# A change to a kernel

A Trainium2 kernel in Tile for eight cores. Each change is traced through the code before it is run; then its result is given, and at the end why.

## The inputs

From the reference program:

~~~python
kernel_name = 'mk_seq_postln_d1_jaxref_r4_52b46f'
~~~

The reference program's inputs, by name, type and shape, before any split over the cores:

~~~text
L0_attn_x: bfloat16 [4, 2048, 256]
L0_attn_Wq: bfloat16 [256, 256]
L0_attn_bq: bfloat16 [256]
L0_attn_Wk: bfloat16 [256, 64]
L0_attn_bk: bfloat16 [64]
L0_attn_Wv: bfloat16 [256, 64]
L0_attn_bv: bfloat16 [64]
L0_attn_Wo: bfloat16 [256, 256]
L0_attn_bo: bfloat16 [256]
L0_ffn_gate_w: bfloat16 [32, 256]
L0_ffn_e_bias: bfloat16 [32]
L0_ffn_up_w: bfloat16 [32, 128, 256]
L0_ffn_down_w: bfloat16 [32, 256, 128]
L0_ffn_shared_up_w: bfloat16 [512, 256]
L0_ffn_shared_down_w: bfloat16 [256, 512]
~~~

## The kernel

This version passes the check below.

~~~python
import numpy as np
import ml_dtypes
from concourse import mybir
import concourse.bass as bass
BF = mybir.dt.bfloat16
F = mybir.dt.float32
A = mybir.AluOpType
ACT = mybir.ActivationFunctionType
AX = mybir.AxisListType
PSUM = bass.MemoryType.PSUM
NB = 8
UNITS = [[0, 1], [2, 3], [4, 5], [6], [7]]
def input_shard_spec():
    return {"L0_attn_x": (("core_a", "core_b"), None, None)}
def _tables():
    bf = ml_dtypes.bfloat16
    r = np.arange(128)
    d = r % 16
    freq = np.exp(-((2.0 * (d // 2)) / 16.0) * np.log(10000.0))
    pos = np.arange(2048)
    ang = freq[:, None] * pos[None, :]
    cos, sin = np.cos(ang), np.sin(ang)
    ck = cos.astype(bf)
    sk = sin.astype(bf)
    csq = np.zeros((2, 128, 1024))
    mask = np.zeros((2, 128, 64))
    for p in range(2):
        posq = np.arange(1024) * 2 + p
        low = (r % 32) < 16
        csq[p] = np.where(low[:, None], cos[:, posq], sin[:, posq])
        mask[p] = (r[:, None] <= (2 * np.arange(64) + p)[None, :])
    return ck, sk, csq.astype(bf), mask.astype(bf), np.eye(128).astype(bf)
def kernel(tc, ins, outs):
    nc = tc.nc
    out = outs[0]
    x = ins["L0_attn_x"]
    ck_d, sk_d, csq_d, mask_d, id_d = [
        nc.inline_tensor(t, name=n) for t, n in zip(_tables(), ["ropeck", "ropesk", "ropecsq", "cmask", "ident"])]
    par = nc.partition_id() % 2
    from contextlib import ExitStack
    with ExitStack() as es:
        P = lambda name, bufs, **k: es.enter_context(tc.tile_pool(name=name, bufs=bufs, **k))
        cp = P("const", 1)
        wk = P("work", 2)
        pp = P("pexp", 18)
        sm = P("small", 3)
        crp = P("crep", 6)
        hp = P("hid", 3)
        evp = P("ev", 2)
        psS = P("psS", 5, space=PSUM)
        psO = P("psO", 1, space=PSUM)
        psH = P("psH", 1, space=PSUM)
        psY = P("psY", 1, space=PSUM)
        dr = P("dram", 1, space=bass.MemoryType.DRAM)
        nc.scalar.preload_act_table_set("natural_log_exp_and_others")
        xT = cp.tile([128, 2, 2048], BF, name="xT")
        wq = cp.tile([128, 3, 256], BF, name="wq")
        wkv = cp.tile([128, 3, 64], BF, name="wkv")
        wv = cp.tile([128, 2, 64], BF, name="wv")
        ck = cp.tile([128, 2048], BF, name="ck")
        sk = cp.tile([128, 2048], BF, name="sk")
        csq = cp.tile([128, 1024], BF, name="csq")
        mask = cp.tile([128, 64], BF, name="mask")
        ident = cp.tile([128, 128], BF, name="ident")
        bvr = cp.tile([128, 64], BF, name="bvr")
        ebr = cp.tile([128, 32], BF, name="ebr")
        xr = cp.tile([128, NB, 256], BF, name="xr")
        wop = cp.tile([128, 4, 256], BF, name="wop")
        va = cp.tile([128, 16, 4, 32], BF, name="va")
        def load_x(a, b):
            nc.sync.dma_start_transpose(out=xT[:, :, a:b], in_=x[0, a:b, :])
        def load_rope(a, b):
            nc.sync.dma_start(ck[:, a:b], ck_d[:, a:b])
            nc.sync.dma_start(sk[:, a:b], sk_d[:, a:b])
        nc.vector.memset(wq[:, 2, :], 0.0)
        nc.vector.memset(wkv[:, 2, :], 0.0)
        nc.scalar.dma_start(wkv[:, 0:2, :], ins["L0_attn_Wk"].rearrange("(c p) n -> p c n", p=128))
        nc.scalar.dma_start(wkv[0:1, 2, :], ins["L0_attn_bk"][None, :])
        nc.scalar.dma_start(wq[:, 0:2, :], ins["L0_attn_Wq"].rearrange("(c p) n -> p c n", p=128))
        nc.scalar.dma_start(wq[0:1, 2, :], ins["L0_attn_bq"][None, :])
        nc.scalar.dma_start(wv[:], ins["L0_attn_Wv"].rearrange("(c p) n -> p c n", p=128))
        load_x(0, 512)
        load_rope(0, 512)
        nc.gpsimd.dma_start(csq[:, 0:512], csq_d[bass.ds(par, 1), :, 0:512].rearrange("o p n -> (o p) n"))
        nc.gpsimd.dma_start(mask[:], mask_d[bass.ds(par, 1), :, :].rearrange("o p n -> (o p) n"))
        nc.gpsimd.memset(va[:, 0:8], 1.0)
        nc.gpsimd.dma_start(bvr[:], ins["L0_attn_bv"][:].partition_broadcast(128))
        load_x(512, 1024)
        load_rope(512, 1024)
        load_x(1024, 2048)
        load_rope(1024, 2048)
        nc.gpsimd.dma_start(csq[:, 512:1024], csq_d[bass.ds(par, 1), :, 512:1024].rearrange("o p n -> (o p) n"))
        nc.gpsimd.dma_start(
            xr[:], x[0].rearrange("(j i q) c -> i j q c", j=NB, q=2)[:, :, bass.ds(par, 1), :].rearrange("i j o c -> i j (o c)"))
        nc.gpsimd.dma_start(ebr[:], ins["L0_ffn_e_bias"][:].partition_broadcast(128))
        nc.gpsimd.memset(wop[:], 0.0)
        nc.gpsimd.memset(va[:, 8:16], 1.0)
        nc.sync.dma_start(ident[:], id_d[:, :])
        wo = ins["L0_attn_Wo"].rearrange("(g hh d) c -> g d hh c", g=4, hh=4)
        for g in range(4):
            nc.sync.dma_start(wop[32 * g:32 * g + 16, :, :], wo[g])
        nc.sync.dma_start(wop[16:17, 0, :], ins["L0_attn_bo"][:][None, :])
        gT = cp.tile([128, 2, 32], BF, name="gT")
        nc.sync.dma_start_transpose(out=gT[:], in_=ins["L0_ffn_gate_w"][:, :])
        upT = cp.tile([128, 2, 4096], BF, name="upT")
        dnT = cp.tile([128, 32, 256], BF, name="dnT")
        suT = cp.tile([128, 2, 512], BF, name="suT")
        sdT = cp.tile([128, 4, 256], BF, name="sdT")
        nc.sync.dma_start_transpose(out=suT[:], in_=ins["L0_ffn_shared_up_w"][:, :])
        nc.sync.dma_start_transpose(out=sdT[:], in_=ins["L0_ffn_shared_down_w"][:, :])
        nc.sync.dma_start_transpose(out=upT[:], in_=ins["L0_ffn_up_w"].rearrange("e i h -> (e i) h"))
        nc.sync.dma_start_transpose(out=dnT[:].rearrange("p e h -> p (e h)"), in_=ins["L0_ffn_down_w"].rearrange("e h i -> (e h) i"))
        eps_t = cp.tile([128, 1], F, name="eps_t")
        nc.vector.memset(eps_t[:], 1e-5)
        wqp = cp.tile([128, 3, 4, 4, 32], BF, name="wqp")
        wka = cp.tile([128, 3, 4, 32], BF, name="wka")
        wkb = cp.tile([128, 3, 4, 32], BF, name="wkb")
        ks = wkv[:].rearrange("p c (g d) -> p c g d", g=4)
        kp = wkv[:].rearrange("p c (g d two) -> p c g d two", g=4, two=2)
        for rep in range(2):
            nc.vector.tensor_copy(wka[:, :, :, rep * 16:rep * 16 + 16], ks)
            dst = wkb[:, :, :, rep * 16:rep * 16 + 16].rearrange("p c g (d two) -> p c g d two", two=2)
            nc.vector.tensor_scalar_mul(dst[:, :, :, :, 0], kp[:, :, :, :, 1], -1.0)
            nc.vector.tensor_copy(dst[:, :, :, :, 1], kp[:, :, :, :, 0])
        for c in range(3):
            qs = wq[:, c, :].rearrange("p (g hh d) -> p hh g d", g=4, hh=4)
            qp = wq[:, c, :].rearrange("p (g hh d two) -> p hh g d two", g=4, hh=4, two=2)
            dst = wqp[:, c, :, :, 16:32].rearrange("p hh g (d two) -> p hh g d two", two=2)
            nc.scalar.copy(wqp[:, c, :, :, 0:16], qs)
            nc.scalar.mul(dst[:, :, :, :, 0], qp[:, :, :, :, 1], -1.0)
            (nc.gpsimd if c < 2 else nc.vector).tensor_copy(dst[:, :, :, :, 1], qp[:, :, :, :, 0])
        bps = psS.tile([128, 512], F, name="bps", tag="S")
        one = cp.tile([1, 1], BF, name="one")
        nc.vector.memset(one[:], 1.0)
        rows = [wqp[0:1, 2, hh].rearrange("p g d -> p (g d)") for hh in range(4)] + \
               [wka[0:1, 2].rearrange("p g d -> p (g d)"), wkb[0:1, 2].rearrange("p g d -> p (g d)")]
        for n, row in enumerate(rows):
            nc.tensor.matmul(bps[:, n:n + 1], lhsT=row, rhs=one[:], start=True, stop=True)
        bcol = cp.tile([128, 6], F, name="bcol")
        nc.vector.tensor_copy(bcol[:], bps[:, 0:6])
        xqT = cp.tile([128, 2, 1024], BF, name="xqT")
        xT4 = xT[:].rearrange("p c (t q) -> p c t q", q=2)
        def own_rows(a, b, eng):
            for c in range(2):
                eng.tensor_copy(xqT[:, c, a:b], xT4[:, c, a:b, bass.ds(par, 1)].rearrange("p t o -> p (t o)"))
        own_rows(0, 256, nc.vector)
        kT = cp.tile([128, 2048], BF, name="kT")
        qT = cp.tile([128, NB, 4, 128], BF, name="qT")
        flip = [0]
        def scratch(shape, dt, early):
            if early:
                return psS.tile(shape, dt, name="scr", tag="S")
            flip[0] ^= 1
            return psH.tile(shape, dt, name="scrh", tag="H") if flip[0] else psY.tile(shape, dt, name="scry", tag="Y")
        def emit_k(a, b, early=False):
            n, sl = b - a, slice(a, b)
            ka = wk.tile([128, 512], F, name="ka")
            kb = wk.tile([128, 512], F, name="kb")
            for w, dst, tab, col in ((wka, ka, ck, 4), (wkb, kb, sk, 5)):
                pa = scratch([128, 512], F, early)
                for c in range(2):
                    nc.tensor.matmul(pa[:, 0:n], lhsT=w[:, c].rearrange("p g d -> p (g d)"), rhs=xT[:, c, sl], start=c == 0, stop=c == 1)
                nc.vector.scalar_tensor_tensor(dst[:, 0:n], in0=pa[:, 0:n], scalar=bcol[:, col:col + 1], in1=tab[:, sl], op0=A.add, op1=A.mult)
            nc.vector.tensor_tensor(kT[:, sl], ka[:, 0:n], kb[:, 0:n], op=A.add)
        def emit_v(a, b, early=False):
            pv = scratch([128, 4, 64], F, early)
            n = (b - a) // 128
            for k in range(n):
                s0 = a + k * 128
                for c in range(2):
                    nc.tensor.matmul(pv[:, k, :], lhsT=xT[:, c, s0:s0 + 128], rhs=wv[:, c, :], start=c == 0, stop=c == 1)
            nc.vector.tensor_tensor(va[:, a // 128:b // 128, :, 0:16], pv[:, 0:n, :].rearrange("p k (g d) -> p k g d", g=4),
                                    bvr[:].rearrange("p (g d) -> p g d", g=4).unsqueeze(1).broadcast_to([128, n, 4, 16]), op=A.add)
        def emit_q(j, hh, early=False):
            pq = scratch([128, 512], F, early)
            for c in range(2):
                nc.tensor.matmul(pq[:, 0:256], lhsT=wqp[:, c, hh].rearrange("p g d -> p (g d)"), rhs=xqT[:, c, j * 128:j * 128 + 256],
                                 start=c == 0, stop=c == 1)
            nc.vector.scalar_tensor_tensor(
                qT[:, j:j + 2, hh, :], in0=pq[:, 0:256].rearrange("p (j t) -> p j t", j=2), scalar=bcol[:, hh:hh + 1],
                in1=csq[:, j * 128:j * 128 + 256].rearrange("p (j t) -> p j t", j=2), op0=A.add, op1=A.mult)
        an = [cp.tile([128, 16, 32], BF, name=f"an{k}") for k in range(2)]
        for t in an:
            nc.gpsimd.memset(t[:], 1.0)
        x1 = cp.tile([128, NB, 256], F, name="x1")
        x1T = cp.tile([128, NB, 2, 128], BF, name="x1T")
        def layer_norm(src, dst, dst2=None):
            st = sm.tile([128, 6], F, name="st")
            mv = sm.tile([128, 2], F, name="mv")
            ls = sm.tile([128, 1], F, name="ls")
            rs = sm.tile([128, 1], F, name="rs")
            nc.vector.bn_stats(st[:], src)
            nc.vector.bn_aggr(mv[:], st[:])
            nc.scalar.activation(ls[:], mv[:, 1:2], ACT.Ln, bias=eps_t[:, 0:1])
            nc.scalar.activation(rs[:], ls[:], ACT.Exp, scale=-0.5)
            nc.vector.tensor_scalar(dst, src, mv[:, 0:1], rs[:, 0:1], op0=A.subtract, op1=A.mult)
            if dst2 is not None:
                nc.gpsimd.tensor_scalar(dst2, src, mv[:, 0:1], rs[:, 0:1], op0=A.subtract, op1=A.mult)
        def qk(j, sb):
            last = sb == 2 * j + 1
            t0 = 64 if last else 0
            n = 128 - t0
            Ss = []
            for g in range(4):
                S = psS.tile([128, 512], F, name="S")
                nc.tensor.matmul(S[:, 0:4 * n].rearrange("p (h t) -> p h t", h=4), lhsT=kT[32 * g:32 * g + 32, sb * 128:(sb + 1) * 128],
                                 rhs=qT[32 * g:32 * g + 32, j, :, t0:128], start=True, stop=True, tile_position=(32 * g, 0))
                Ss.append(S)
            Ps = []
            for g in range(4):
                Pt = pp.tile([128, 512], BF, name="Pt")
                nc.scalar.activation(Pt[:, 0:4 * n], Ss[g][:, 0:4 * n], ACT.Exp, scale=0.25)
                if sb >= 2 * j:
                    v = Pt[:, 0:4 * n].rearrange("p (h t) -> p h t", h=4)[:, :, 0:64]
                    nc.vector.tensor_tensor(v, v, mask[:].unsqueeze(1).broadcast_to([128, 4, 64]), op=A.mult)
                Ps.append(Pt)
            return Ps
        st = {}
        def order(j):
            return [2 * j, 2 * j + 1] + list(range(2 * j))
        def pv(j, sb, Ps):
            first, last = sb == order(j)[0], sb == order(j)[-1]
            if first:
                st["O", j] = psO.tile([128, 512], F, name="O")
            O = st["O", j]
            t0 = 64 if sb == 2 * j + 1 else 0
            n = 128 - t0
            for g in range(4):
                nc.tensor.matmul(O[32 * g:32 * g + 32, :].rearrange("p (h t) -> p h t", h=4)[:, :, t0:128],
                                 lhsT=va[:, sb, g, :], rhs=Ps[g][:, 0:4 * n].rearrange("p (h t) -> p h t", h=4),
                                 start=first, stop=last, tile_position=(0, 32 * g), skip_group_check=True)
            if last:
                ot = wk.tile([128, 16, 32], F, name="ot")
                nc.vector.transpose(ot[:].rearrange("p b r -> p (b r)"), O[:])
                rc = sm.tile([128, 16], F, name="rc")
                nc.vector.reciprocal(rc[:], ot[:, :, 16])
                a = an[j % 2]
                nc.vector.tensor_tensor(a[:, :, 0:16], ot[:, :, 0:16], rc[:].unsqueeze(2).broadcast_to([128, 16, 16]), op=A.mult)
                aT = wk.tile([128, 512], BF, name="aT")
                nc.vector.transpose(aT[:], a[:].rearrange("p b r -> p (b r)"))
                st["aT", j] = aT
        def proj(j):
            aT = st["aT", j]
            po = psH.tile([128, 512], F, name="po", tag="H")
            for hh in range(4):
                nc.tensor.matmul(po[:, 0:256], lhsT=aT[:, hh * 128:(hh + 1) * 128], rhs=wop[:, hh, :], start=hh == 0, stop=hh == 3)
            r1 = wk.tile([128, 256], F, name="r1")
            nc.vector.tensor_tensor(r1[:], po[:, 0:256], xr[:, j, :], op=A.add)
            x1b = wk.tile([128, 256], BF, name="x1b")
            layer_norm(r1[:], x1b[:], x1[:, j, :])
            st["x1b", j] = x1b
        def flipx(j):
            x1b = st["x1b", j]
            pt = psH.tile([128, 2, 128], BF, name="pt", tag="H")
            for c in range(2):
                nc.tensor.transpose(pt[:, c, :], x1b[:, c * 128:(c + 1) * 128], ident[:])
            nc.vector.tensor_copy(x1T[:, j], pt[:])
        def route1(js):
            n = len(js)
            lg = psH.tile([128, 2, 32], F, name="lg", tag="H")
            for k, j in enumerate(js):
                for c in range(2):
                    nc.tensor.matmul(lg[:, k, :], lhsT=x1T[:, j, c, :], rhs=gT[:, c, :], start=c == 0, stop=c == 1)
            sg = sm.tile([128, n, 32], F, name="sg")
            nc.scalar.activation(sg[:], lg[:, 0:n, :], ACT.Exp, scale=-1.0)
            nc.vector.tensor_scalar_add(sg[:], sg[:], 1.0)
            nc.vector.reciprocal(sg[:], sg[:])
            sc = sm.tile([128, n, 32], F, name="sc")
            nc.vector.tensor_tensor(sc[:], sg[:], ebr[:].unsqueeze(1).broadcast_to([128, n, 32]), op=A.add)
            pr = sc[:].rearrange("p n (m two) -> p (n m) two", two=2)
            mx = sm.tile([128, n * 16], F, name="mx")
            ad = sm.tile([128, n * 16], F, name="ad")
            nc.vector.tensor_tensor(mx[:], pr[:, :, 0], pr[:, :, 1], op=A.max)
            nc.vector.tensor_tensor(ad[:], pr[:, :, 0], pr[:, :, 1], op=A.add)
            mx2 = mx[:].rearrange("p (m two) -> p m two", two=2)
            ad2 = ad[:].rearrange("p (m two) -> p m two", two=2)
            gs = sm.tile([128, n, 12], F, name="gs")
            g2 = sm.tile([128, n, 8], F, name="g2")
            gr = sm.tile([128, n, 12], F, name="gr")
            nc.gpsimd.memset(gs[:, :, 8:12], 1e30)
            v3 = lambda ap: ap.rearrange("p (n g) -> p n g", n=n)
            nc.vector.tensor_tensor(gs[:, :, 0:8], v3(mx2[:, :, 0]), v3(mx2[:, :, 1]), op=A.add)
            nc.vector.tensor_tensor(g2[:], v3(ad2[:, :, 0]), v3(ad2[:, :, 1]), op=A.max)
            nc.vector.tensor_tensor(gs[:, :, 0:8], gs[:, :, 0:8], g2[:], op=A.max)
            t8 = sm.tile([128, n, 8], F, name="t8")
            gm = sm.tile([128, n, 8], F, name="gm")
            for k in range(n):
                nc.vector.max(t8[:, k, :], gs[:, k, :])
                nc.vector.match_replace(gr[:, k, :], in_to_replace=t8[:, k, :], in_values=gs[:, k, :], imm_value=-1e30)
            nc.vector.tensor_scalar(gm[:], gr[:, :, 0:8], -1e29, None, op0=A.is_le)
            ms = sm.tile([128, n, 34], F, name="ms")
            mr = sm.tile([128, n, 34], F, name="mr")
            nc.gpsimd.memset(ms[:, :, 32:34], 1e30)
            for k in range(n):
                nc.vector.tensor_tensor(ms[:, k, 0:32].rearrange("p (g u) -> p g u", u=4), sc[:, k, :].rearrange("p (g u) -> p g u", u=4),
                                        gm[:, k, :].unsqueeze(2).broadcast_to([128, 8, 4]), op=A.mult)
                nc.vector.max(t8[:, k, :], ms[:, k, :])
                nc.vector.match_replace(mr[:, k, :], in_to_replace=t8[:, k, :], in_values=ms[:, k, :], imm_value=-1e30)
            sl = sm.tile([128, n, 32], F, name="sl")
            nc.vector.tensor_scalar(sl[:], mr[:, :, 0:32], -1e29, None, op0=A.is_le)
            w = sm.tile([128, n, 32], F, name="w")
            nc.vector.tensor_tensor(w[:], sg[:], sl[:], op=A.mult)
            sw = sm.tile([128, n], F, name="sw")
            nc.vector.tensor_reduce(sw[:], w[:], axis=AX.X, op=A.add)
            nc.vector.tensor_scalar_add(sw[:], sw[:], 1e-20)
            nc.vector.reciprocal(sw[:], sw[:])
            nc.vector.tensor_tensor(w[:], w[:], sw[:].unsqueeze(2).broadcast_to([128, n, 32]), op=A.mult)
            nc.vector.tensor_scalar_max(w[:], w[:], 1e-18)
            nc.scalar.activation(w[:], w[:], ACT.Ln, scale=2.5)
            nc.scalar.activation(w[:], w[:], ACT.Exp, scale=0.5)
            cq = sm.tile([128, n, 32], BF, name="cq")
            nc.vector.tensor_tensor(cq[:], w[:], sl[:], op=A.mult)
            st["cq", js[0]] = cq
        def route2(js):
            n = len(js)
            cq = st["cq", js[0]]
            ct = psH.tile([32, 2, 128], BF, name="ct", tag="H")
            for k in range(n):
                nc.tensor.transpose(ct[:, k, :], cq[:, k, :], ident[:])
            cs = sm.tile([32, n * 128], BF, name="cs")
            nc.vector.tensor_copy(cs[:], ct[:, 0:n, :].rearrange("p k t -> p (k t)"))
            cd = dr.tile([32, n * 128], BF, name=f"cd{js[0]}")
            nc.sync.dma_start(cd[:], cs[:])
            st["cr", js[0]] = []
            for q in range(4):
                cr = crp.tile([128, 8, n * 128], BF, name="cr")
                nc.sync.dma_start(cr[:], cd[8 * q:8 * q + 8, :].partition_broadcast(128))
                st["cr", js[0]].append(cr)
        def up(js, e0, shared):
            n = len(js)
            T = 128 * n
            epb = 512 // T
            H = psH.tile([128, epb, T], F, name="H", tag="H")
            for k in range(epb):
                e = e0 + k
                for c in range(2):
                    lt = suT[:, c, e * 128:(e + 1) * 128] if shared else upT[:, c, e * 128:(e + 1) * 128]
                    nc.tensor.matmul(H[:, k, :].rearrange("p (j t) -> p j t", j=n), lhsT=lt,
                                     rhs=x1T[:, js[0]:js[0] + n, c, :], start=c == 0, stop=c == 1)
            g = hp.tile([128, epb, T], BF, name="g")
            if shared:
                nc.vector.tensor_scalar_max(g[:], H[:], 0.0)
            else:
                cr = st["cr", js[0]][e0 // 8]
                nc.vector.scalar_tensor_tensor(g[:], in0=H[:], scalar=0.0, in1=cr[:, e0 % 8:e0 % 8 + epb, :], op0=A.max, op1=A.mult)
            h2 = hp.tile([128, epb, T], BF, name="h2")
            nc.gpsimd.tensor_tensor(h2[:], g[:], g[:], op=A.mult)
            st["h2", js[0], e0, shared] = h2
        def down(js, e0, shared, first, last):
            n = len(js)
            epb = 4 // n
            if first:
                Y = psY.tile([128, 2, 256], F, name="Y")
                st["Y", js[0]] = Y
            Y, h2 = st["Y", js[0]], st["h2", js[0], e0, shared]
            for k in range(epb):
                e = e0 + k
                rhs = sdT[:, e, :] if shared else dnT[:, e, :]
                for th in range(n):
                    nc.tensor.matmul(Y[:, th, :], lhsT=h2[:, k, th * 128:(th + 1) * 128], rhs=rhs,
                                     start=(first and k == 0 and th == 0), stop=(last and k == epb - 1), skip_group_check=True)
            if last:
                ob = wk.tile([128, n, 256], BF, name="ob")
                for k, j in enumerate(js):
                    r2 = wk.tile([128, 256], F, name="r2")
                    nc.vector.tensor_tensor(r2[:], Y[:, k, :], x1[:, j, :], op=A.add)
                    layer_norm(r2[:], ob[:, k, :])
                send(js, ob)
        def send(js, ob):
            n = len(js)
            ev = evp.tile([128, n, 8, 256], BF, name="ev")
            with tc.collective(replica_groups=[list(range(8))], shared_outs=[ev[:]], sems=1) as cc:
                (recv,) = cc.sems
                inc = cc.remote_dma_broadcast_einops(ev[:], ob[:], remote_sem=recv, repeat="R p j c -> S p j R c")
                cc.wait_inc(recv, inc, acquire=[ev[:]])
            for k, j in enumerate(js):
                nc.sync.dma_start(out[:, 256 * j:256 * (j + 1), :].rearrange("b (i q) c -> i b (q c)", q=2),
                                  ev[:, k].rearrange("p (b q) c -> p b (q c)", q=2))
        steps = [(j, sb) for j in range(NB) for sb in order(j)]
        unit_of = {js[-1]: js for js in UNITS}
        pvq, moeq, due = [], [], {}
        q2 = lambda j, h: [lambda: emit_q(j, h), lambda: emit_q(j, h + 1)]
        extra = {0: [lambda: emit_k(256, 512)], 1: [lambda: emit_v(0, 256)], 2: [lambda: emit_v(256, 512)],
                 3: [lambda: own_rows(256, 512, nc.vector), lambda: emit_k(512, 1024)],
                 4: [lambda: emit_v(512, 1024)] + q2(2, 0), 5: q2(2, 2),
                 6: [lambda: emit_k(1024, 1536)], 7: [lambda: emit_v(1024, 1536), lambda: own_rows(512, 1024, nc.gpsimd)],
                 8: [lambda: emit_k(1536, 2048)], 9: [lambda: emit_v(1536, 2048)],
                 10: q2(4, 0), 11: q2(4, 2), 12: q2(6, 0), 13: q2(6, 2)}
        def at(k, fn):
            due.setdefault(k, []).append(fn)
        def after_pv(j, k):
            at(k + 2, lambda: proj(j))
            at(k + 4, lambda: flipx(j))
            if j in unit_of:
                js = unit_of[j]
                epb = 4 // len(js)
                at(k + 5, lambda: route1(js))
                at(k + 8, lambda: route2(js))
                seq = [(e, True) for e in range(0, 4, epb)] + [(e, False) for e in range(0, 32, epb)]
                for i, (e, sh) in enumerate(seq):
                    moeq.append((k + 6 if sh else k + 11, js, e, sh, i == 0, i == len(seq) - 1))
        downs = []
        def moe_up(k):
            if moeq and moeq[0][0] <= k:
                _, js, e, sh, first, last = moeq.pop(0)
                up(js, e, sh)
                downs.append((k + 2, js, e, sh, first, last))
                return True
            return False
        def moe_down(k):
            if downs and downs[0][0] <= k:
                _, js, e, sh, first, last = downs.pop(0)
                down(js, e, sh, first, last)
        with tc.manual_schedule(engines={mybir.EngineType.PE}):
            emit_k(0, 256, True)
            for hh in range(4):
                emit_q(0, hh, True)
            k = 0
            while k < len(steps) or pvq or due or moeq or downs:
                if k < len(steps):
                    j, sb = steps[k]
                    pvq.append((k + 2, j, sb, qk(j, sb)))
                moe_up(k)
                if pvq and pvq[0][0] <= k:
                    _, j, sb, Ps = pvq.pop(0)
                    pv(j, sb, Ps)
                    if sb == order(j)[-1]:
                        after_pv(j, k)
                for fn in due.pop(k, []) + extra.pop(k, []):
                    fn()
                moe_down(k)
                if k % 3 == 2 or k >= len(steps):
                    moe_up(k)
                    moe_down(k)
                k += 1
~~~

## The check

Each version is built for the chip and then run in the instruction-level simulator with its race detector on. The run must end, and the outputs must be finite and agree with the reference within bounds. A version can fail by a data race, a semaphore race, a deadlock, NaN or inf, wrong values, a read of memory that it has not written, or a refusal by the build. The simulator fills memory that was never written with NaN and refuses most reads of bytes that still belong to an earlier tile. Tile gives a tile its slot at its first write; tiles of one tag take their slots in the order in which the code first writes them, while other ready work may be reordered; a deadlock over slots is found when the kernel is built. The race detector takes semaphore waits and drains, with what follows from them, as order. Queue order serves between TensorE's matmuls and transposes, except in the row-tile case below; on another engine it does not order a compute instruction's write after an earlier compute instruction's read, whatever the distance. It also counts as data races, when nothing orders them, two engines on one PSUM bank and 32-partition quadrant, reads included; two matmuls from different row tiles of one tiling mode into one bank and quadrant; and two Pool instructions in which different Q7 cores both read or both write the same 16 partitions, the cores being counted from each operand's start partition. A wait on an engine's compute instruction covers its earlier compute instructions. Most reads of SBUF or PSUM bytes last written under another tensor's name are refused, padding included.

## Change 1, to the kernel above

~~~diff
--- before.py
+++ after.py
@@ -9,7 +9,7 @@
 AX = mybir.AxisListType
 PSUM = bass.MemoryType.PSUM
 NB = 8
-UNITS = [[0, 1], [2, 3], [4, 5], [6], [7]]
+UNITS = [[0], [1], [2], [3], [4, 5], [6], [7]]
 def input_shard_spec():
     return {"L0_attn_x": (("core_a", "core_b"), None, None)}
 def _tables():
@@ -146,22 +146,20 @@
         own_rows(0, 256, nc.vector)
         kT = cp.tile([128, 2048], BF, name="kT")
         qT = cp.tile([128, NB, 4, 128], BF, name="qT")
-        flip = [0]
+        st = {}
         def scratch(shape, dt, early):
-            if early:
-                return psS.tile(shape, dt, name="scr", tag="S")
-            flip[0] ^= 1
-            return psH.tile(shape, dt, name="scrh", tag="H") if flip[0] else psY.tile(shape, dt, name="scry", tag="Y")
-        def emit_k(a, b, early=False):
+            return psS.tile(shape, dt, name="scr", tag="S") if early else psH.tile(shape, dt, name="scrh", tag="H")
+        def emit_k(a, b, half, early=False):
             n, sl = b - a, slice(a, b)
-            ka = wk.tile([128, 512], F, name="ka")
-            kb = wk.tile([128, 512], F, name="kb")
-            for w, dst, tab, col in ((wka, ka, ck, 4), (wkb, kb, sk, 5)):
-                pa = scratch([128, 512], F, early)
-                for c in range(2):
-                    nc.tensor.matmul(pa[:, 0:n], lhsT=w[:, c].rearrange("p g d -> p (g d)"), rhs=xT[:, c, sl], start=c == 0, stop=c == 1)
-                nc.vector.scalar_tensor_tensor(dst[:, 0:n], in0=pa[:, 0:n], scalar=bcol[:, col:col + 1], in1=tab[:, sl], op0=A.add, op1=A.mult)
-            nc.vector.tensor_tensor(kT[:, sl], ka[:, 0:n], kb[:, 0:n], op=A.add)
+            w, tab, col = ((wka, ck, 4), (wkb, sk, 5))[half]
+            kk = wk.tile([128, 512], F, name=f"k{half}")
+            pa = scratch([128, 512], F, early)
+            for c in range(2):
+                nc.tensor.matmul(pa[:, 0:n], lhsT=w[:, c].rearrange("p g d -> p (g d)"), rhs=xT[:, c, sl], start=c == 0, stop=c == 1)
+            nc.vector.scalar_tensor_tensor(kk[:, 0:n], in0=pa[:, 0:n], scalar=bcol[:, col:col + 1], in1=tab[:, sl], op0=A.add, op1=A.mult)
+            if half:
+                nc.vector.tensor_tensor(kT[:, sl], st["ka"][:, 0:n], kk[:, 0:n], op=A.add)
+            st["ka"] = kk
         def emit_v(a, b, early=False):
             pv = scratch([128, 4, 64], F, early)
             n = (b - a) // 128
@@ -185,12 +183,12 @@
         x1 = cp.tile([128, NB, 256], F, name="x1")
         x1T = cp.tile([128, NB, 2, 128], BF, name="x1T")
         def layer_norm(src, dst, dst2=None):
-            st = sm.tile([128, 6], F, name="st")
+            bs = sm.tile([128, 6], F, name="bs")
             mv = sm.tile([128, 2], F, name="mv")
             ls = sm.tile([128, 1], F, name="ls")
             rs = sm.tile([128, 1], F, name="rs")
-            nc.vector.bn_stats(st[:], src)
-            nc.vector.bn_aggr(mv[:], st[:])
+            nc.vector.bn_stats(bs[:], src)
+            nc.vector.bn_aggr(mv[:], bs[:])
             nc.scalar.activation(ls[:], mv[:, 1:2], ACT.Ln, bias=eps_t[:, 0:1])
             nc.scalar.activation(rs[:], ls[:], ACT.Exp, scale=-0.5)
             nc.vector.tensor_scalar(dst, src, mv[:, 0:1], rs[:, 0:1], op0=A.subtract, op1=A.mult)
@@ -215,7 +213,6 @@
                     nc.vector.tensor_tensor(v, v, mask[:].unsqueeze(1).broadcast_to([128, 4, 64]), op=A.mult)
                 Ps.append(Pt)
             return Ps
-        st = {}
         def order(j):
             return [2 * j, 2 * j + 1] + list(range(2 * j))
         def pv(j, sb, Ps):
@@ -326,17 +323,19 @@
                 cr = crp.tile([128, 8, n * 128], BF, name="cr")
                 nc.sync.dma_start(cr[:], cd[8 * q:8 * q + 8, :].partition_broadcast(128))
                 st["cr", js[0]].append(cr)
-        def up(js, e0, shared):
+        def up_part(js, e0, shared, k):
             n = len(js)
             T = 128 * n
             epb = 512 // T
-            H = psH.tile([128, epb, T], F, name="H", tag="H")
-            for k in range(epb):
-                e = e0 + k
-                for c in range(2):
-                    lt = suT[:, c, e * 128:(e + 1) * 128] if shared else upT[:, c, e * 128:(e + 1) * 128]
-                    nc.tensor.matmul(H[:, k, :].rearrange("p (j t) -> p j t", j=n), lhsT=lt,
-                                     rhs=x1T[:, js[0]:js[0] + n, c, :], start=c == 0, stop=c == 1)
+            if k == 0:
+                st["H"] = psH.tile([128, epb, T], F, name="H", tag="H")
+            H, e = st["H"], e0 + k
+            for c in range(2):
+                lt = suT[:, c, e * 128:(e + 1) * 128] if shared else upT[:, c, e * 128:(e + 1) * 128]
+                nc.tensor.matmul(H[:, k, :].rearrange("p (j t) -> p j t", j=n), lhsT=lt,
+                                 rhs=x1T[:, js[0]:js[0] + n, c, :], start=c == 0, stop=c == 1)
+            if k < epb - 1:
+                return
             g = hp.tile([128, epb, T], BF, name="g")
             if shared:
                 nc.vector.tensor_scalar_max(g[:], H[:], 0.0)
@@ -346,25 +345,21 @@
             h2 = hp.tile([128, epb, T], BF, name="h2")
             nc.gpsimd.tensor_tensor(h2[:], g[:], g[:], op=A.mult)
             st["h2", js[0], e0, shared] = h2
-        def down(js, e0, shared, first, last):
+        def down_part(js, e0, shared, k, first, last):
             n = len(js)
-            epb = 4 // n
-            if first:
-                Y = psY.tile([128, 2, 256], F, name="Y")
-                st["Y", js[0]] = Y
-            Y, h2 = st["Y", js[0]], st["h2", js[0], e0, shared]
-            for k in range(epb):
-                e = e0 + k
-                rhs = sdT[:, e, :] if shared else dnT[:, e, :]
-                for th in range(n):
-                    nc.tensor.matmul(Y[:, th, :], lhsT=h2[:, k, th * 128:(th + 1) * 128], rhs=rhs,
-                                     start=(first and k == 0 and th == 0), stop=(last and k == epb - 1), skip_group_check=True)
-            if last:
+            if first and k == 0:
+                st["Y"] = psY.tile([128, 2, 256], F, name="Y")
+            Y, h2, e = st["Y"], st["h2", js[0], e0, shared], e0 + k
+            rhs = sdT[:, e, :] if shared else dnT[:, e, :]
+            for th in range(n):
+                nc.tensor.matmul(Y[:, th, :], lhsT=h2[:, k, th * 128:(th + 1) * 128], rhs=rhs,
+                                 start=(first and k == 0 and th == 0), stop=(last and k == 4 // n - 1), skip_group_check=True)
+            if last and k == 4 // n - 1:
                 ob = wk.tile([128, n, 256], BF, name="ob")
-                for k, j in enumerate(js):
+                for i, j in enumerate(js):
                     r2 = wk.tile([128, 256], F, name="r2")
-                    nc.vector.tensor_tensor(r2[:], Y[:, k, :], x1[:, j, :], op=A.add)
-                    layer_norm(r2[:], ob[:, k, :])
+                    nc.vector.tensor_tensor(r2[:], Y[:, i, :], x1[:, j, :], op=A.add)
+                    layer_norm(r2[:], ob[:, i, :])
                 send(js, ob)
         def send(js, ob):
             n = len(js)
@@ -377,59 +372,156 @@
                 nc.sync.dma_start(out[:, 256 * j:256 * (j + 1), :].rearrange("b (i q) c -> i b (q c)", q=2),
                                   ev[:, k].rearrange("p (b q) c -> p b (q c)", q=2))
         steps = [(j, sb) for j in range(NB) for sb in order(j)]
-        unit_of = {js[-1]: js for js in UNITS}
-        pvq, moeq, due = [], [], {}
-        q2 = lambda j, h: [lambda: emit_q(j, h), lambda: emit_q(j, h + 1)]
-        extra = {0: [lambda: emit_k(256, 512)], 1: [lambda: emit_v(0, 256)], 2: [lambda: emit_v(256, 512)],
-                 3: [lambda: own_rows(256, 512, nc.vector), lambda: emit_k(512, 1024)],
-                 4: [lambda: emit_v(512, 1024)] + q2(2, 0), 5: q2(2, 2),
-                 6: [lambda: emit_k(1024, 1536)], 7: [lambda: emit_v(1024, 1536), lambda: own_rows(512, 1024, nc.gpsimd)],
-                 8: [lambda: emit_k(1536, 2048)], 9: [lambda: emit_v(1536, 2048)],
-                 10: q2(4, 0), 11: q2(4, 2), 12: q2(6, 0), 13: q2(6, 2)}
-        def at(k, fn):
-            due.setdefault(k, []).append(fn)
-        def after_pv(j, k):
-            at(k + 2, lambda: proj(j))
-            at(k + 4, lambda: flipx(j))
-            if j in unit_of:
-                js = unit_of[j]
-                epb = 4 // len(js)
-                at(k + 5, lambda: route1(js))
-                at(k + 8, lambda: route2(js))
-                seq = [(e, True) for e in range(0, 4, epb)] + [(e, False) for e in range(0, 32, epb)]
-                for i, (e, sh) in enumerate(seq):
-                    moeq.append((k + 6 if sh else k + 11, js, e, sh, i == 0, i == len(seq) - 1))
-        downs = []
-        def moe_up(k):
-            if moeq and moeq[0][0] <= k:
-                _, js, e, sh, first, last = moeq.pop(0)
-                up(js, e, sh)
-                downs.append((k + 2, js, e, sh, first, last))
-                return True
-            return False
-        def moe_down(k):
-            if downs and downs[0][0] <= k:
-                _, js, e, sh, first, last = downs.pop(0)
-                down(js, e, sh, first, last)
+        unit_of = {j: js for js in UNITS for j in js}
+        LAT, MM, MMS = 90, 131, 70
+        clk = {"pe": 0, "act": 0, "dve": 0, "pool": 0, "h": 0, "o": 0, "y": 0}
+        ends, ready_k = [], {}
+        pvq, chain, ups, downs = [], [], [], []
+        def run(eng, ready, dur):
+            clk[eng] = max(clk[eng], ready) + dur
+            return clk[eng]
+        def chain_op(ready, dur, fn, done):
+            chain.append((ready, dur, fn, done))
+        def pv_done(j, t):
+            clk["o"] = run("dve", t + LAT, 600) + LAT
+            r = run("dve", 0, 1100) + LAT
+            chain_op(r, 4 * MM, lambda: proj(j), lambda t: proj_done(j, t))
+        def proj_done(j, t):
+            clk["h"] = run("dve", t + LAT, 340) + LAT
+            r = run("dve", 0, 420) + 900 + 330
+            chain_op(r, 2 * MMS, lambda: flipx(j), lambda t: flip_done(j, t))
+        def flip_done(j, t):
+            clk["h"] = run("dve", t + LAT, 200) + LAT
+            js = unit_of[j]
+            if j != js[-1]:
+                return
+            n, r = len(js), clk["h"]
+            chain_op(r, 130 * n, lambda: route1(js), lambda t: route1_done(js, t))
+            for e in range(0, 4, 4 // n):
+                ups.append([r, js, e, True, 0])
+        def route1_done(js, t):
+            clk["h"] = t + 500
+            clk["dve"] = max(clk["dve"], t) + 1800
+            chain_op(t + 5000 + 1200 * len(js), MMS * len(js), lambda: route2(js), lambda t: route2_done(js, t))
+        def route2_done(js, t):
+            clk["h"] = run("dve", t + LAT, 120) + LAT
+            for e in range(0, 32, 4 // len(js)):
+                ups.append([t + 6000 + 40 * e, js, e, False, 0])
+        def early_op(ready, deadline, dur, fn, evac):
+            early.append((ready, deadline, dur, fn, evac))
+        early = []
+        early_op(0, 1, 4 * MMS, lambda: emit_v(0, 256), 340)
+        early_op(0, 2, 4 * MM, lambda: emit_k(256, 512, 0), 340)
+        early_op(0, 2, 4 * MM, lambda: emit_k(256, 512, 1), 700)
+        early_op(0, 2, 4 * MMS, lambda: emit_v(256, 512), 340)
+        early_op(2500, 5, 4 * MM, lambda: (own_rows(256, 512, nc.vector), emit_k(512, 1024, 0)), 1100)
+        early_op(2500, 5, 4 * MM, lambda: emit_k(512, 1024, 1), 1200)
+        for hh in range(4):
+            early_op(3000, 5, 2 * MM, lambda hh=hh: emit_q(2, hh), 340)
+        early_op(2500, 6, 8 * MMS, lambda: emit_v(512, 1024), 340)
+        early_op(9000, 16, 4 * MM, lambda: (own_rows(512, 1024, nc.gpsimd), emit_k(1024, 1536, 0)), 600)
+        early_op(9000, 17, 4 * MM, lambda: emit_k(1024, 1536, 1), 1200)
+        early_op(9000, 18, 8 * MMS, lambda: emit_v(1024, 1536), 340)
+        for hh in range(4):
+            early_op(9000, 18, 2 * MM, lambda hh=hh: emit_q(4, hh), 340)
+        early_op(9000, 34, 4 * MM, lambda: emit_k(1536, 2048, 0), 600)
+        early_op(9000, 35, 4 * MM, lambda: emit_k(1536, 2048, 1), 1200)
+        early_op(9000, 36, 8 * MMS, lambda: emit_v(1536, 2048), 340)
+        for hh in range(4):
+            early_op(9000, 36, 2 * MM, lambda hh=hh: emit_q(6, hh), 340)
+        def do_early():
+            _, _, dur, fn, evac = early.pop(0)
+            t = run("pe", clk["h"], dur)
+            fn()
+            clk["h"] = run("dve", t + LAT, evac) + LAT
+        kq, up_cur = 0, [None]
+        def do_qk():
+            j, sb = steps[kq]
+            w = 0.56 if sb == 2 * j + 1 else 1
+            t = run("pe", ends[-2] + LAT if len(ends) > 1 else 0, int(400 * w))
+            Ps = qk(j, sb)
+            last = 0
+            for g in range(4):
+                e = run("act", t + LAT - 60 * (3 - g), int(480 * w))
+                ends.append(e)
+                last = run("dve", e + LAT, 205) if sb >= 2 * j else e
+            pvq.append((last + LAT, j, sb, Ps))
+        def do_pv():
+            _, j, sb, Ps = pvq.pop(0)
+            t = run("pe", 0, 400)
+            pv(j, sb, Ps)
+            if sb == order(j)[-1]:
+                pv_done(j, t)
+        def do_up():
+            u = up_cur[0] or ups.pop(0)
+            _, js, e, sh, k = u
+            epb = 4 // len(js)
+            t = run("pe", 0, 2 * (MM if len(js) == 2 else MMS))
+            up_part(js, e, sh, k)
+            u[4] += 1
+            up_cur[0] = u if u[4] < epb else None
+            if up_cur[0] is None:
+                g = run("dve", t + LAT, 610)
+                clk["h"] = g + LAT
+                downs.append([run("pool", g + LAT, 1110) + LAT, js, e, sh, 0])
+        def do_down():
+            d = downs[0]
+            _, js, e, sh, k = d
+            epb = 4 // len(js)
+            first, last = sh and e == 0, not sh and e + epb == 32
+            t = run("pe", 0, len(js) * MM)
+            down_part(js, e, sh, k, first, last)
+            d[4] += 1
+            if d[4] == epb:
+                downs.pop(0)
+                if last:
+                    clk["y"] = run("dve", t + LAT, 340 * len(js)) + LAT
+        def pick():
+            t = clk["pe"]
+            if early and early[0][1] <= kq:
+                return do_early
+            c = []
+            if kq < len(steps):
+                r = ends[-2] + LAT if len(ends) > 1 else 0
+                if r <= t + 60:
+                    return "qk"
+                c.append((r, "qk"))
+            free = up_cur[0] is None
+            chain.sort(key=lambda o: o[0])
+            if free and chain:
+                c.append((max(chain[0][0], clk["h"]), "chain"))
+            if pvq:
+                j, sb = pvq[0][1:3]
+                c.append((max(pvq[0][0], clk["o"] if sb == order(j)[0] else 0), do_pv))
+            if downs:
+                d = downs[0]
+                c.append((max(d[0], clk["y"] if d[3] and d[2] == 0 and d[4] == 0 else 0), do_down))
+            if not free:
+                c.append((0, do_up))
+            elif ups:
+                c.append((max(ups[0][0], clk["h"]), do_up))
+            if free and early:
+                c.append((max(early[0][0], clk["h"]), do_early))
+            for r, a in c[1:] if kq < len(steps) else c:
+                if r <= t:
+                    return a
+            r, a = min(c, key=lambda o: o[0])
+            clk["pe"] = max(t, r)
+            return a
         with tc.manual_schedule(engines={mybir.EngineType.PE}):
-            emit_k(0, 256, True)
+            emit_k(0, 256, 0, True)
+            emit_k(0, 256, 1, True)
             for hh in range(4):
                 emit_q(0, hh, True)
-            k = 0
-            while k < len(steps) or pvq or due or moeq or downs:
-                if k < len(steps):
-                    j, sb = steps[k]
-                    pvq.append((k + 2, j, sb, qk(j, sb)))
-                moe_up(k)
-                if pvq and pvq[0][0] <= k:
-                    _, j, sb, Ps = pvq.pop(0)
-                    pv(j, sb, Ps)
-                    if sb == order(j)[-1]:
-                        after_pv(j, k)
-                for fn in due.pop(k, []) + extra.pop(k, []):
+            while kq < len(steps) or pvq or chain or ups or downs or early:
+                a = pick()
+                if a == "qk":
+                    do_qk()
+                    kq += 1
+                elif a == "chain":
+                    _, dur, fn, done = chain.pop(0)
+                    t = run("pe", 0, dur)
                     fn()
-                moe_down(k)
-                if k % 3 == 2 or k >= len(steps):
-                    moe_up(k)
-                    moe_down(k)
-                k += 1
+                    done(t)
+                else:
+                    a()
~~~

### Trace

1. Hunks in order.
   - `UNITS` becomes `[[0], [1], [2], [3], [4, 5], [6], [7]]`.
   - `scratch` uses tag S early, else psH tag H (1 slot).
   - `emit_k` is split into halves through `st["ka"]`, tags k0/k1.
   - `layer_norm`'s stats tile is renamed `bs`; `st` moves up.
   - `up` becomes `up_part`, one expert per call, with `st["H"]` held across calls.
   - `down` becomes `down_part`, with one `st["Y"]` in psY (1 slot).
   - The step loop becomes a greedy planner with model clocks `clk` and `pick()`, which fixes PE order under `manual_schedule`.

2. Names. `st` is defined before `emit_k`, and renaming the stats tile to `bs` avoids shadowing. Half 0 stores `st["ka"] = kk`; half 1 reads it before overwriting. `early` is a FIFO, so no other `emit_k` falls between the halves. PSUM stays 5+1+1+1 = 8 banks. This closes.

3. Does the psH slot stay consistent while `up_part` holds H over several calls? Chain work asks `if free and chain`, and voluntary early work asks `if free and early`. The first lines of `pick` differ: `if early and early[0][1] <= kq: return do_early`, with no `free`. A forced early op while `up_cur[0]` is set would first-write a `scrh` tile of tag H between two writes of the open H. The planner must be run to see whether that occurs.

4. First trips. qk0 ends at 400, and `emit_v(0,256)` is forced at kq=1. At kq=2 three early ops are forced, ending at PE 5799. At kq=5 `emit_k(512,1024,1)` and four `emit_q(2,..)` are forced, ending near 15842; at kq=6 `emit_v(512,1024)`, ending at 16922. No `ups` entry exists yet, because `flip_done(0)` comes near 24600. `emit_k(1024,1536,0)` runs voluntarily at about 20700. These close on an empty `ups`.

5. Middle trips. Unit 0's shared up runs at 26931–27891, with a qk between its parts (`r <= t + 60` returns "qk" whatever `up_cur` is). Unit 1's shared up ends near 31499 and sets `h` to about 36900. At kq=17 `emit_k(1024,1536,1)` is forced, and at kq=18 `emit_v` and four `emit_q(4,..)`, ending near 42478. `up_cur` is None throughout, since unit 0's experts become ready only at `t + 6000`, about 49350. These close by count.

6. What is left: `emit_k(1536,2048,0)` runs voluntarily near 46066. Then `flip_done(2)` leaves `h` near 51105. Now `ups` holds eight expert groups of unit 0 and eight of unit 1, then unit 2's shared group. Ups and early both wait on `h`, and ups stand earlier in `c`, so the early list starves. `emit_k(1536,2048,1)` (deadline 35), `emit_v` (36) and four `emit_q(6,..)` (36) wait to be forced.

7. Running on from 53059: unit 0's expert groups finish near 54019, 57808, 59158, 62892, 64884 and 66768. A qk falls inside several of them. At 70923 kq becomes 34; pv work and four `down_part` calls bring PE to 72247. The next qk is ready near 72363, above 72307, so `do_up` runs part 0 of group 7, ending 72387. Then qk is due and step 34 is issued, making kq 35 with `up_cur[0]` at k=1.

8. The next `pick` sees deadline 35 <= 35 and returns `do_early`. `emit_k(1536,2048,1)` takes `psH.tile(..., tag="H")`. Its first matmul needs the only H slot. That slot is freed after all accessors of `st["H"]`: six more matmuls for k=1..3 and the `scalar_tensor_tensor` evacuation. Under the fixed PE order those matmuls stand behind the waiting one. That is a cycle on one slot, found when the kernel is built. The hand timing carries tens of nanoseconds of slack at the last choice. A miss at 35 leaves 36 as a second chance, and a partly done up is common while PE is saturated.

9. Is `st["Y"]` per unit? The old key was `st["Y", js[0]]`, and `moeq` ran shared then experts of one unit in sequence. Now `flip_done` appends unit 1's shared ups near 29000, while `route2_done(0)` appends unit 0's experts near 43300. `downs` is FIFO, so unit 1's shared down runs with `first and k == 0` and replaces `st["Y"]`. The gate `clk["y"]` is still 0 then and holds nothing back.

10. Unit 0's experts then accumulate into the tile opened by unit 1. Its own shared sum is dropped and unit 1's is added. Unit 1's experts do not open a tile. The Trainium skill's PSUM page states that a matmul without `first_mm` adds where the written bit is set, so the foreign sum stays. The old Y tile has no reader, so its slot frees and this alone does not hang. It would give finite wrong outputs on every schedule reached.

11. Other places.
    - `hp` has 3 slots for h2. `downs` precede `ups` in `c`, so ups do not run far ahead.
    - `crp` has 6 slots and each unit takes 4, so unit 1's third `cr` waits for unit 0's first to be read. Those reads need only unit 0's tiles, loaded earlier on the queue, so this makes progress.
    - `own_rows(512, 1024, nc.gpsimd)` is emitted before `emit_q(4,..)` reads those columns.

12. Ranking. Two faults stand. The unguarded deadline inserts an H-tag tile into an open up group; by the hand run it occurs at kq=35 and stops the build. The shared `st["Y"]` mixes units and gives wrong values, but only if the build ends. The first is met earlier, though it rests on model clocks. The forecast is a slot deadlock at build, with wrong values as the fallback.

Verdict before the run: it deadlocks (chance of passing: 2 in 100).

### Result

The version deadlocked.

~~~text
concourse.bass_interp.DeadlockException: Deadlock detected!
Tile cr_1381 (needed by I-1382, InstDMACopy from kernel.py::324) is waiting for a slot of tag 'cr' (without tag= or offset=, a tile's tag is its name) of pool 'crep' (bufs=6); all of that tag's slots are held by cr_1016, cr_1018, cr_1020, cr_1022, cr_1379, cr_966.
Tile scrh_1634 (needed by I-1635, InstMatmult from kernel.py::158) is waiting for a slot of tag 'H' of pool 'psH' (bufs=1); all of that tag's slots are held by H_1614.
If the tiles on a line above must be live at the same time, raise bufs= for their tag or give some of them another tag.
Core 0, ins I-1384, InstDMACopy from kernel.py::324 deadlocked waiting for instruction I-1382, InstDMACopy from kernel.py::324 to start in instruction I-1384
Core 0, ins I-1386, InstDMACopy from kernel.py::324 deadlocked waiting for instruction I-1384, InstDMACopy from kernel.py::324 to start in instruction I-1386
Core 0, ins I-1636, InstMatmult from kernel.py::158 deadlocked waiting for instruction I-1635, InstMatmult from kernel.py::158 to start in instruction I-1636
Core 0, ins I-1637, InstTensorScalarPtr from kernel.py::159 deadlocked waiting for instruction I-1636, InstMatmult from kernel.py::158 to complete in instruction I-1637
Core 0, ins I-1638, InstTensorTensor from kernel.py::161 deadlocked waiting for instruction I-1637, InstTensorScalarPtr from kernel.py::159 to complete in instruction I-1638
Core 0, ins I-1639, InstMatmult from kernel.py::226 deadlocked waiting for instruction I-1636, InstMa
~~~

## Trying a fix

Step 8: `scrh_1634`, first written by I-1635 in `emit_k`, needs the H slot of the open `H_1614`. `cr_1381` is likely a follower: `cr_966` stays held because its readers wait behind that stop. Steps 9 and 10 name the second fault, mended too by queueing units whole.

~~~diff
--- before.py
+++ after.py
@@ -400,4 +400,6 @@
             for e in range(0, 4, 4 // n):
                 ups.append([r, js, e, True, 0])
+            for e in range(0, 32, 4 // n):
+                ups.append([float("inf"), js, e, False, 0])
         def route1_done(js, t):
             clk["h"] = t + 500
@@ -406,6 +408,7 @@
         def route2_done(js, t):
             clk["h"] = run("dve", t + LAT, 120) + LAT
-            for e in range(0, 32, 4 // len(js)):
-                ups.append([t + 6000 + 40 * e, js, e, False, 0])
+            for u in ups:
+                if u[1] == js and not u[3]:
+                    u[0] = t + 6000 + 40 * u[2]
         def early_op(ready, deadline, dur, fn, evac):
             early.append((ready, deadline, dur, fn, evac))
@@ -480,5 +483,5 @@
             t = clk["pe"]
             if early and early[0][1] <= kq:
-                return do_early
+                return do_early if up_cur[0] is None else do_up
             c = []
             if kq < len(steps):
~~~

A due early op now lets the open group finish, so no tag H tile enters between its parts and no deadline slips past a `qk`. `ups` and `downs` run unit by unit, so one `st["Y"]` and one psY slot serve. Experts at infinity are never picked, since `chain` then still holds their route. The new risk is the changed schedule: forced work may let `qk` run ahead of `pv` against 18 `Pt` slots. That seems modest. Chance of passing: 77 in 100.

The patched version passed the check.

The passing run confirms that the patched lines leave no slot cycle and that the values agree. It tests neither hunk alone, so the `st["Y"]` fault is not shown separately, and the patched version was not run on a chip. By the code each hunk removes the fault that it is aimed at. It gives up running a later unit's shared group before an earlier unit's experts.

## Why change 1 failed

With one slot for a tag and a fixed PE order, a new tile of that tag must not be first written by PE before PE's last use of the open tile: it waits for matmuls that stand behind it. The pool `psH` has one slot by the code, and `manual_schedule` holds the order. Before the change `up` emitted a whole group in one call, so no other tile of tag H could come between its matmuls.

The second rule is that one `st["Y"]` serves only if units follow each other whole. The key `st["Y", js[0]]` and the order of `moeq` gave that before.

On a chip. The build stops while the instructions are being ordered, so no program exists and nothing reaches a chip.

The trace in hindsight. Step 8 decided it, on steps 3 and 7, and the build stopped on a half of `emit_k` as it foresaw. Step 11 weighed `crp` by unit 1's third tile; the message shows a later one, likely unit 2's second. The patched version keeps `crp` at 6 slots and passes, which fits that line being a consequence. The mixed `st["Y"]` of steps 9 and 10 was never run alone, since the build stopped first. The patched version queues each unit's experts behind its shared groups at `flip_done`, which removes it.

To carry over. When a group that holds a single-slot PSUM tile is split into separately planned parts under a fixed PE order, check every branch of the planner, the deadline branch first, for a way to emit another tile of that tag while the group is open. Check too that state kept under one key is not reopened by a later unit before the earlier unit has finished with it.
